# A change to a kernel

A Trainium2 kernel in raw Bass for eight cores. Each change is traced through the code before it is run; then its result is given, and at the end why.

## The inputs

From the reference program:

~~~python
kernel_name = 'mk_seq_postln_d1_jaxref_2048_8da6fa'
~~~

The reference program's inputs, by name, type and shape, before any split over the cores:

~~~text
L0_attn_x: float32 [8, 4096, 2048]
L0_attn_wq: float32 [2048, 2048]
L0_attn_wk: float32 [2048, 2048]
L0_attn_wv: float32 [2048, 2048]
L0_attn_wu: float32 [2048, 2048]
L0_attn_wo: float32 [2048, 2048]
L0_ffn_sim_matrix: float32 [2048, 16]
L0_ffn_gates: float32 [16]
L0_ffn_q_proj: float32 [16, 2048, 128]
L0_ffn_k_proj: float32 [16, 2048, 128]
L0_ffn_v_proj: float32 [16, 2048, 128]
L0_ffn_o_proj: float32 [16, 128, 2048]
~~~

## The kernel

This version passes the check below. Parts that the changes do not touch are left out, as marked.

~~~python
import contextlib
import math
import numpy as np
import ml_dtypes
import concourse.bass as bass
import concourse.mybir as mybir
from concourse.bass_utils import run_bass_kernel_spmd
F32 = mybir.dt.float32
BF16 = mybir.dt.bfloat16
AF = mybir.ActivationFunctionType
ALU = mybir.AluOpType
AX = mybir.AxisListType
L = 4096
D = 2048
NCH = 16
NH = 16
E = 16
NT = 32
ISC = 1.0 / math.sqrt(128.0)
NEG = -1.0e9
def fmap(ap):
    return ap.rearrange("(j p) n -> p j n", p=128)
def build_program():
    nc = bass.Bass("TRN2", target_bir_lowering=False,
                   dynamic_dma_scratch_size=16384)
    x_fm = nc.dram_tensor("x_fm", [D, L], F32, kind="ExternalInput").ap()
    wT = {k: nc.dram_tensor(k, [D, D], F32, kind="ExternalInput").ap()
          for k in ["wqT", "wkT", "wvT", "wuT", "woT"]}
    pallh = {k: nc.dram_tensor(k, [D, D], F32, kind="ExternalInput").ap()
             for k in ["pallq", "pallk", "pallv"]}
    oproj_h = nc.dram_tensor("oprojh", [128, E, D], F32,
                             kind="ExternalInput").ap()
    sim_h = nc.dram_tensor("sim", [D, E], F32, kind="ExternalInput").ap()
    gates_h = nc.dram_tensor("gates", [E, 1], F32, kind="ExternalInput").ap()
    z_fm = nc.dram_tensor("z_fm", [D, L], F32, kind="ExternalOutput").ap()
    xbf_s = nc.dram_tensor("xbf_s", [8, 128, NCH, 512], BF16,
                           kind="Internal").ap()
    oub_s = nc.dram_tensor("oub_s", [8, 128, NH, 512], BF16,
                           kind="Internal").ap()
    ybf_s = nc.dram_tensor("ybf_s", [8, 128, NCH, 512], BF16,
                           kind="Internal").ap()
    y32_s = nc.dram_tensor("y32_s", [D, L], F32, kind="Internal").ap()
    w3_s = nc.dram_tensor("w3_s", [80, L], BF16, kind="Internal").ap()
# ... lines 44 to 51 left out
    for h in range(128):
        if h % 32 < E:
            selg_np[h, h % 32] = 1.0
    selg_h = nc.inline_tensor(selg_np, "c_selg").ap()
    bm_np = np.zeros((128, 128), dtype=np.float32)
    bm_np[16::32, :] = 1.0 / D
    bm_h = nc.inline_tensor(bm_np, "c_bm").ap()
    o1x128_h = nc.inline_tensor(np.ones((1, 128), dtype=np.float32),
                                "c_o1x128").ap()
    cv_h = nc.inline_tensor(
        np.broadcast_to(np.array([1e-5], np.float32), (128, 1)).copy(),
        "c_cv").ap()
    sel3_np = np.zeros((80, E, 128), dtype=ml_dtypes.bfloat16)
    for h in range(E):
        for part in range(3):
            sel3_np[32 * part + h, h, :] = 1.0
    sel3_h = nc.inline_tensor(sel3_np.reshape(80, E * 128), "c_sel3").ap()
    A = contextlib.ExitStack()
    with A:
        sem = lambda n: A.enter_context(nc.semaphore(n))
        A.enter_context(nc.sbuf_tensor("fence", [128, 106000], BF16))
        top = [16512]
        def at(name, shape, dt=F32, off=None):
            size = 4 if dt == F32 else 2
            for n in shape[1:]:
                size *= n
            size = (size + 31) // 32 * 32
            if off is None:
                off = top[0]
            top[0] = off + size
            return nc.alloc_sbuf_tensor_at(name, shape, dt, offset=off)
# ... lines 83 to 85 left out
        ones128 = at("ones128", [128, 128], BF16)
# ... lines 87 to 90 left out
        bm = at("bm", [128, 128])
# ... lines 92 to 103 left out
        top[0] = rt16_off + 1280
# ... lines 105 to 107 left out
        mid_off = ar0_off + 65536
# ... lines 109 to 159 left out
        top[0] = hi_off + 32768
        wstage = at("wstage", [128, 8, 128], BF16)
        accf1 = at("accf1", [128, 128])
        accf2 = at("accf2", [128, 128])
        assert top[0] <= top_off
        rstd = at("rstd", [128, 512], off=mid_off + 8192)
        aoN = at("aoN", [128, 512])
        invL = at("invL", [128, 512])
        a2 = at("a2", [128, 20, 512], off=ar1_off)
        waoT_0 = at("waoT_0", [128, E, 512], BF16)
        w3 = at("w3", [80, L], BF16)
        waoT_1 = at("waoT_1", [128, E, 512], BF16, off=hi_off)
        ys = at("ys", [128, 4, 512])
        asq = at("asq", [128, 2, 512], BF16)
        pt = at("pt", [128, 6, 512], BF16)
        m2 = at("m2", [128, 512], BF16)
        mx = at("mx", [128, 4, 8])
        negm = at("negm", [128, 4])
        sel3 = at("sel3", [80, E, 128], BF16)
        assert top[0] <= top_off
        with nc.psum_tensor("p0a", [1, 16], F32) as p0a, \
                nc.psum_tensor("p0b", [128, 16], F32) as p0b, \
                nc.psum_tensor("p0c", [128, 16], F32) as p0c:
            pass
        with nc.psum_tensor("pKV", [128, 1024], F32) as pKV, \
                nc.psum_tensor("pP", [128, 3, 1024], F32) as pP:
            pass
        with nc.psum_tensor("pN", [128, 2, 512], F32) as pN, \
                nc.psum_tensor("pQU", [128, 4, 512], F32) as pQU, \
                nc.psum_tensor("pO", [128, 2, 512], F32) as pO:
            pass
        with nc.psum_tensor("pX", [128, 4, 32], F32) as pX:
            pass
        with nc.psum_tensor("pBS", [128, 512], F32) as pBS:
            pass
        with nc.psum_tensor("pXw", [16, 512], F32) as pXw, \
                nc.psum_tensor("pR", [128, 512], F32) as pR, \
                nc.psum_tensor("pW", [128, 4, 512], F32) as pW, \
                nc.psum_tensor("pS1", [128, 512], F32) as pS1, \
                nc.psum_tensor("pS2", [128, 512], F32) as pS2:
            pass
        with nc.psum_tensor("pE0", [128, 1024], F32) as pE0, \
                nc.psum_tensor("pE1", [128, 1024], F32) as pE1, \
                nc.psum_tensor("pE2", [128, 1024], F32) as pE2, \
                nc.psum_tensor("pT3", [128, 512], BF16) as pT3:
            pass
        pPE = [pE1, pE2, pE0]
        with nc.psum_tensor("pAO", [128, 512], F32) as pAO, \
                nc.psum_tensor("pL", [128, 512], F32) as pL, \
                nc.psum_tensor("pO2", [128, 2, 512], F32) as pO2, \
                nc.psum_tensor("pSS", [128, 512], F32) as pSS, \
                nc.psum_tensor("pM", [128, 512], F32) as pM, \
                nc.psum_tensor("pS", [128, 2, 512], F32) as pS:
            pass
        def load_arena(e, arena, src, done):
            for g in range(4):
                e.dma_start(arena[:, 4 * g:4 * g + 4, :],
                            fmap(src)[:, 4 * g:4 * g + 4, :]
                            ).then_inc(done, 16)
# ... lines 219 to 222 left out
        def sp_setup(e):
            for dst, src in [
                    (selg[:], selg_h[:]), (bm[:], bm_h[:]),
                    (simn[:, :, 0:16],
                     sim_h.rearrange("(a p) b -> p a b", p=128)),
                    (sigG[:], gates_h.rearrange("e o -> o e")),
                    (o1x128[:], o1x128_h[:]), (constv[:], cv_h[:]),
                    (identb[:], identb_h[:]), (identf[:], identf_h[:]),
                    (causal[:], causal_h[:])]:
                e.dma_start(dst, src).then_inc(s_const, 16)
# ... lines 233 to 268 left out
        def ac_setup(e):
            e.wait_ge(s_const, 144)
            e.activation(sigG[:], sigG[:], AF.Exp,
                         scale=-1.0).then_inc(s_p0s, 1)
            e.wait_ge(s_p0p, 1)
            e.activation(simbc[0:1, :], p0a[:], AF.Sqrt).then_inc(s_p0s, 1)
        def pe_setup(e):
# ... lines 276 to 281 left out
            e.matmul(p0b[:], o1x128[:], simbc[0:1, :], start=True,
                     stop=True).then_inc(s_p0p, 1)
            e.matmul(p0c[:], o1x128[:], sigG[:], start=True,
                     stop=True).then_inc(s_p0p, 1)
            e.wait_ge(s_p0v, 8)
            for j in range(NCH):
# ... lines 288 to 291 left out
            e.matmul(p0b[:], o1x128[:], negcs[:], start=True,
                     stop=True).then_inc(s_p0p, 1)
            e.wait_ge(s_p0v, 12)
        s_kx = [sem(f"k0_and_x0_loaded{g}") for g in range(4)]
# ... lines 296 to 314 left out
        use_of = {ug: i for i, ug in enumerate(uses)}
        def load_half(e, dst, src, c0, g, done):
            e.dma_start(dst[:, 4 * g:4 * g + 4, :],
                        fmap(src)[:, 4 * g:4 * g + 4, c0:c0 + 1024]
                        ).then_inc(done, 16)
        def wait_x(e, q):
            if q == 0:
                return
            if q < 8:
                e.wait_ge(s_xa[q % 2], 64 * ((q + 1) // 2))
            else:
                e.wait_ge(s_xl[q % 2], 16 * ((q - 8) // 2 + 1))
        def wait_chunk_done(e, q):
            if q < 16:
                e.wait_ge(s_vp, 4 * q + 4)
            else:
                e.wait_ge(s_u, 8 * (q - 15))
        def po_kv(e):
            def load_x(q):
                if q >= 2:
                    wait_chunk_done(e, q - 2)
                    e.wait_ge(s_xst[q % 2], 16 * (q // 2))
                for g in range(4):
                    e.dma_start(xb[:, q % 2, 4 * g:4 * g + 4, :],
                                fmap(x_fm)[:, 4 * g:4 * g + 4,
                                           q * 512:(q + 1) * 512]
                                ).then_inc(s_xa[q % 2], 16)
# ... lines 342 to 375 left out
        def load_xb(e, q):
            t = q % 8
            wait_chunk_done(e, q - 2)
            if q < 10:
                e.wait_ge(s_xst[t % 2], 64)
            e.dma_start(xb[:, q % 2, :, :], xbf_s[t]
                        ).then_inc(s_xl[q % 2], 16)
        def sp_kv(e):
            for t in range(8):
                if t == 0:
                    for g in range(4):
                        e.wait_ge(s_kx[g], 32)
                else:
                    wait_x(e, t)
                e.dma_start(xbf_s[t], xb[:, t % 2, :, :]
                            ).then_inc(s_xst[t % 2], 16)
            for q in range(8, 17):
                load_xb(e, q)
        def pe_kv(e):
            def slot(kind, G):
                return pP[:, use_of[kind, G] % 3, :]
            def wait_slot(kind, G):
                u = use_of[kind, G]
                if u >= 3:
                    k0, G0 = uses[u - 3]
                    e.wait_ge(s_kev if k0 == "K" else s_vev, G0 + 1)
            def project(kind, G, j0, j1):
                w = (ar0a, ar0b, ar1a, ar1b)[2 * (G // 32) + (kind == "V")]
# ... lines 404 to 412 left out
                if j1 == NCH:
                    mm.then_inc(s_kp if kind == "K" else s_vp, 1)
            def kv(G):
                e.wait_ge(s_kev, G + 1)
# ... lines 417 to 450 left out
        def ac_kv(e):
            def cast_kv(p):
                e.wait_ge(s_kvmm, 32 * p + 32)
                e.activation(
                    KVb[:, 8 * p:8 * p + 8, :].rearrange("p a b -> p (a b)"),
                    pKV[:], AF.Copy).then_inc(s_kvb, 1)
            for G in range(64):
                if G == 33:
# ... lines 459 to 462 left out
                e.activation(ktm[:, G % 3, :], pP[:, use_of["K", G] % 3, :],
                             AF.Relu, scale=ISC).then_inc(s_kev, 1)
            cast_kv(1)
        def ve_kv(e):
            for G in range(64):
                e.wait_ge(s_vp, G + 1)
                if G >= 3:
                    e.wait_ge(s_kvmm, G - 2)
                e.tensor_copy(vtmr[:, G % 3, :],
                              pP[:, use_of["V", G] % 3, :]
                              ).then_inc(s_vev, 1)
# ... lines 474 to 483 left out
        def pe_qu(e):
            def o_product(hc, s):
                x = 8 * hc + s
                e.wait_ge(s_qev, x + 1)
                if x >= 2:
                    e.wait_ge(s_vb, x - 1)
                e.matmul(pO[:, s % 2, :], KVb[:, 8 * (hc // 8) + s, :],
                         qsb[:, s % 2, :], start=True,
                         stop=True).then_inc(s_o, 1)
            def norm(hc, s):
                x = 8 * hc + s
                e.wait_ge(s_osq, x + 1)
                if x >= 2:
                    e.wait_ge(s_iv, x - 1)
                else:
                    e.wait_ge(s_kvb, 2)
                e.matmul(pN[:, s % 2, :], ones128[:], osq[:, s % 2, :],
                         start=True, stop=True).then_inc(s_n, 1)
            for hc in range(16):
                wQ, wU = (ar0a, ar0b) if hc < 8 else (ar1a, ar1b)
# ... lines 504 to 509 left out
                for grp in range(16):
                    s = grp % 8
                    u = 16 * hc + grp
                    if u >= 4:
                        h0, g0 = (u - 4) // 16, (u - 4) % 16
                        e.wait_ge(s_qev if g0 < 8 else s_uev,
                                  8 * h0 + g0 % 8 + 1)
                    w = wQ if grp < 8 else wU
                    for j in range(NCH):
# ... lines 519 to 524 left out
                        elif j == 13 and 1 <= grp <= 8:
                            norm(hc, grp - 1)
                    mm.then_inc(s_q if grp < 8 else s_u, 1)
        def ac_qu(e):
            def relu(hc, s):
                x = 8 * hc + s
                e.wait_ge(s_q, x + 1)
                if x >= 2:
                    e.wait_ge(s_o, x - 1)
                e.activation(qsb[:, s % 2, :],
                             pQU[:, (16 * hc + s) % 4, :], AF.Relu,
                             scale=ISC).then_inc(s_qev, 1)
            def square(hc, s):
                x = 8 * hc + s
                e.wait_ge(s_o, x + 1)
                if x >= 2:
                    e.wait_ge(s_n, x - 1)
                e.activation(osq[:, s % 2, :], pO[:, s % 2, :],
                             AF.Square).then_inc(s_osq, 1)
            def inverse(hc, s):
                x = 8 * hc + s
                e.wait_ge(s_iv, x + 1)
                e.activation(inv[:, s % 2, :], inv[:, s % 2, :],
                             AF.Ln).then_inc(s_inv, 1)
                e.wait_ge(s_inv, 2 * x + 1)
                e.activation(inv[:, s % 2, :], inv[:, s % 2, :], AF.Exp,
                             scale=-0.5).then_inc(s_inv, 1)
            def silu(hc, s):
                x = 8 * hc + s
                e.wait_ge(s_u, x + 1)
                if x >= 2:
                    e.wait_ge(s_vo, x - 1)
                e.activation(uf[:, x % 2, :],
                             pQU[:, (16 * hc + 8 + s) % 4, :],
                             AF.Silu).then_inc(s_uev, 1)
# ... lines 560 to 570 left out
        def ve_qu(e):
            def clamp(hc, s):
                x = 8 * hc + s
                e.wait_ge(s_n, x + 1)
                e.tensor_scalar(inv[:, s % 2, :], pN[:, s % 2, :],
                                1.0 / 128.0, 1e-24, ALU.mult,
                                ALU.max).then_inc(s_iv, 1)
            def scale(hc, s):
                x = 8 * hc + s
                e.wait_ge(s_inv, 2 * x + 2)
                e.tensor_tensor(osb[:, s, :], pO[:, s % 2, :],
                                inv[:, s % 2, :],
                                ALU.mult).then_inc(s_vb, 1)
            def gate(hc, s):
                x = 8 * hc + s
                e.wait_ge(s_vb, x + 1)
                e.wait_ge(s_uev, x + 1)
                if x >= 4:
                    e.wait_ge(s_ost[x // 2 % 2], 16 * (x // 4))
                e.tensor_tensor(oust[:, x % 4, :], osb[:, s, :],
                                uf[:, x % 2, :], ALU.mult
                                ).then_inc(s_vo, 1)
# ... lines 593 to 599 left out
            def store(p):
                hc, s = p // 4, 2 * (p % 4)
                e.wait_ge(s_vo, 2 * p + 2)
                h = 8 * (hc // 8) + s
                e.dma_start(oub_s[hc % 8][:, h:h + 2, :],
                            oust[:, 2 * (p % 2):2 * (p % 2) + 2, :]
                            ).then_inc(s_ost[p % 2], 16)
# ... lines 607 to 641 left out
        NVU = 27
        WTE = 5
# ... lines 644 to 652 left out
        steps_before = [0]
# ... lines 654 to 657 left out
        def wait_y_stored(e, c):
            for g in range(4 * c, 4 * c + 4):
                e.wait_ge(s_ybs[g % 5], 32 * (g // 5 + 1))
# ... lines 661 to 691 left out
        def sp_first_ou(e):
            wait_chunk_done(e, 30)
            for i in range(2):
                e.wait_ge(s_ost[i], 16 * 18)
            e.dma_start(ou_0[:], oub_s[0]).then_inc(s_oul[0], 16)
        def sp_wo(e):
            def load_ou(c):
                if c == 1:
                    for i in range(2):
                        e.wait_ge(s_ost[i], 512)
                else:
                    e.wait_ge(s_wg, 16 * (c - 1))
                e.dma_start(ou[c % 2][:], oub_s[c]
                            ).then_inc(s_oul[c % 2], 16)
            def load_x(n):
                t, s = n // 16, n % 16
                if n >= 4:
                    e.wait_ge(s_av, n - 3)
                e.dma_start(
                    xs[:, n % 4, :],
                    x_fm[s * 128:(s + 1) * 128, t * 512:(t + 1) * 512]
                ).then_inc(s_xp[n % 4], 16)
            def store_y(m):
                c, p = m // 8, m % 8
                e.wait_ge(s_ln, 2 * m + 2)
                e.dma_start(
                    fmap(y32_s)[:, 2 * p:2 * p + 2,
                                c * 512:(c + 1) * 512],
                    abuf[:, (2 * m) % 20:(2 * m) % 20 + 2, :]
                ).then_inc(s_yst[m // 2 % 5], 16)
            def store_w(p):
                e.wait_ge(s_wte, 5 * p + 5)
                e.dma_start(w3_s[:, p * 512:(p + 1) * 512],
                            w3r[:]).then_inc(s_wts, 16)
# ... lines 726 to 742 left out
        def pe_wo(e):
# ... lines 744 to 765 left out
            def means(p):
                e.wait_ge(s_rc, p + 1)
                if p > 0:
                    e.wait_ge(s_mm1, 2 * p)
                e.matmul(pS1[:], bm[:], r128[:], start=True,
                         stop=True).then_inc(s_bm, 1)
                e.wait_ge(s_s2, p + 1)
                if p > 0:
                    e.wait_ge(s_wte, WTE * p)
                e.matmul(pBS[:], bm[:], s2c[:], start=True,
                         stop=True).then_inc(s_bs, 1)
            def ltrans(p):
                e.wait_ge(s_var, p + 1)
                for u in range(4):
                    us = slice(u * 128, (u + 1) * 128)
                    e.matmul(pX[:, u, 0:16], r128[:, us], selg[:],
                             start=True, stop=True)
                for u in range(4):
                    us = slice(u * 128, (u + 1) * 128)
                    mm = e.matmul(pX[:, u, 16:17], vb1[0:1, us],
                                  onesf[0:1, :], start=True, stop=True)
                mm.then_inc(s_tt, 1)
            def wtrans(p):
                e.wait_ge(s_vu, NVU * p + 27)
                for u in range(4):
                    mm = e.transpose(pXw[:, u * 128:(u + 1) * 128],
                                     wrt[:, 4 * p + u, :], identf[:])
                mm.then_inc(s_wtp, 1)
# ... lines 794 to 823 left out
        def ac_wo(e):
            def square(n):
                e.wait_ge(s_av, n + 1)
                if n >= 5:
                    e.wait_ge(s_st, (n - 5) // 4 + 1)
                e.activation(asq1[:, n % 5, :], abuf[:, n % 20, :],
                             AF.Square).then_inc(s_sq, 1)
            def square_sums(p):
                e.wait_ge(s_st, 4 * p + 4)
                if p > 0:
                    e.wait_ge(s_bs, p)
                e.activation(s2c[:], pS2[:], AF.Copy).then_inc(s_s2, 1)
            def mean(p):
                e.wait_ge(s_bm, p + 1)
                if p > 0:
                    e.wait_ge(s_ln, 16 * p)
                    e.wait_ge(s_var, p)
                e.activation(mu1[:], pS1[:], AF.Copy).then_inc(s_mm1, 1)
                e.activation(musq1[:], pS1[:],
                             AF.Square).then_inc(s_mm1, 1)
            def rsqrt(p):
                e.wait_ge(s_var, p + 1)
                e.activation(rs1[:], vb1[:], AF.Ln,
                             bias=constv[:, 0:1]).then_inc(s_rt, 1)
                e.wait_ge(s_rt, 2 * p + 1)
                e.activation(rs1[:], rs1[:], AF.Exp,
                             scale=-0.5).then_inc(s_rt, 1)
            def tokens(p):
                e.wait_ge(s_vu, NVU * p + 2)
                e.activation(rtk[:, 2, :], rtk[:, 0, :], AF.Ln,
                             bias=constv[:, 0:1]).then_inc(s_tk, 1)
                e.activation(rtk[:, 3, :], rtk[:, 1, :], AF.Ln,
                             scale=float(D)).then_inc(s_tk, 1)
                e.wait_ge(s_tk, 4 * p + 2)
                e.activation(rtk[:, 2, :], rtk[:, 2, :], AF.Exp,
                             scale=-0.5).then_inc(s_tk, 1)
                e.activation(rtk[:, 3, :], rtk[:, 3, :], AF.Exp,
                             scale=0.5).then_inc(s_tk, 1)
            def rexp(p):
                e.wait_ge(s_vu, NVU * p + 23)
                e.activation(rt16[:, 0, :], rt16[:, 3, :],
                             AF.Exp).then_inc(s_ex, 1)
# ... lines 866 to 888 left out
        def ve_wo(e):
            def add_res(n):
                e.wait_ge(s_wg, n + 1)
                e.wait_ge(s_xp[n % 4], 16 * (n // 4 + 1))
                if n >= 20:
                    g = n // 4
                    e.wait_ge(s_yst[g % 5], 32 * (g // 5))
                    e.wait_ge(s_ybs[g % 5], 32 * (g // 5))
                e.tensor_tensor(abuf[:, n % 20, :], pW[:, n % 4, :],
                                xs[:, n % 4, :], ALU.add).then_inc(s_av, 1)
            def variance(p):
                e.wait_ge(s_lg, 4 * p + 4)
                if p > 0:
                    e.wait_ge(s_tt, p)
                    e.wait_ge(s_rt, 2 * p)
                e.tensor_copy(r128[:], pR[:]).then_inc(s_rc, 1)
                e.wait_ge(s_mm1, 2 * p + 2)
                e.wait_ge(s_bs, p + 1)
                e.tensor_tensor(vb1[:], pBS[:], musq1[:],
                                ALU.subtract).then_inc(s_var, 1)
# ... lines 909 to 926 left out
            def tokens(p):
                e.wait_ge(s_tt, p + 1)
                v0 = pX[:, :, 16:17].rearrange("p a o -> p (a o)")
                e.tensor_copy(rtk[:, 0, :], v0).then_inc(s_vu, 1)
                e.tensor_single_scalar(rtk[:, 1, :], v0, 1e-36,
                                       ALU.max).then_inc(s_vu, 1)
# ... lines 933 to 994 left out
            def route2(p):
                n = NVU * p + 7
                e.wait_ge(s_ex, p + 1)
                e.reduce_sum(col(0), d3(0), axis=AX.X).then_inc(s_vu, 1)
                e.wait_ge(s_vu, n + 17)
                e.reciprocal(rtc[:, 0:4], rtc[:, 0:4]).then_inc(s_vu, 1)
                e.tensor_tensor(d3(2), d3(0), d3(1),
                                ALU.mult).then_inc(s_vu, 1)
                e.wait_ge(s_vu, n + 19)
                e.tensor_tensor(wrt[:, 4 * p:4 * p + 4, :], d3(2), bcc(0),
                                ALU.mult).then_inc(s_vu, 1)
# ... lines 1006 to 1060 left out
        s_mixs = sem("mix_step")
# ... lines 1062 to 1065 left out
        def wpart(pi, hf, j, nn):
            if pi == 0:
                return (ar1b, ar1a)[hf][:, j, nn * 512:(nn + 1) * 512]
            c0 = hf * 1024 + nn * 512
            return (arena0 if pi == 1 else arena1)[:, j, c0:c0 + 512]
        def po_mix(e):
            load_arena(e, arena0, pallh["pallk"], s_pk)
            e.wait_ge(s_pe, first_of[1])
            load_arena(e, arena1, pallh["pallv"], s_pv)
        def ac_mix(e):
            e.wait_ge(s_pe, first_of[2])
            e.wait_ge(s_t3, 8)
            for h in range(E):
                if h >= 3:
                    e.wait_ge(s_oc, stage_user[h] + 1)
                e.dma_start(ostg[stage_of[h]][:], oproj_h[:, h, :]
                            ).then_inc(s_op[stage_of[h]], 16)
        def sp_mix(e):
            for i in range(3, len(seq)):
                load_y(e, i)
        def steps_of_tile(pi, g):
            x = max(x for x, it in enumerate(items)
                    if it[1] == pi and it[2] == g)
            return steps_before[x + 1]
        def mix_item(e, x, between=None):
# ... lines 1091 to 1102 left out
            if x in trans_at:
                k = trans_at[x]
                src = qtm if k < 8 else ktm2
                e.wait_ge(s_mixs,
                          steps_of_tile(k // 8, 4 * (k % 8) + 3))
                if k > 0:
# ... lines 1109 to 1115 left out
            if x >= 3:
                e.wait_ge(s_mixs, steps_before[x - 3] + 1)
            for j in range(NCH):
                if j == 4 and between:
# ... lines 1120 to 1128 left out
        def pe_mix(e):
            for x in range(2, len(items)):
                mix_item(e, x)
        def mix(e, x):
# ... lines 1133 to 1144 left out
            if x > 0:
                e.wait_ge(s_mixs, n)
            e.tensor_tensor(
                wstage[:, :, :],
# ... lines 1149 to 1151 left out
                .broadcast_to([128, 8, 128]),
                ALU.mult).then_inc(s_mixs, 1)
            e.wait_ge(s_mixs, n + 1)
            e.reduce_sum(
                acc.rearrange("p (b o) -> p b o", o=1),
                wstage[:, :, :].rearrange("p a b -> p b a"),
                axis=AX.X).then_inc(s_mixs, 1)
            if hf:
                e.wait_ge(s_mixs, n + 2)
                e.tensor_tensor(accf2[:], accf2[:], part,
                                ALU.add).then_inc(s_mixs, 1)
                e.wait_ge(s_mixs, n + 3)
                e.tensor_copy(dst[:, g, :], accf2[:]).then_inc(s_mixs, 1)
            if pi == 2 and hf and g >= 16:
                h = g - 16
# ... lines 1167 to 1180 left out
        def ve_mix(e):
            for x in range(4, len(items)):
                mix(e, x)
        s_m2z = sem("shift_rows_zeroed")
        s_w3 = sem("w_rows_loaded")
# ... lines 1186 to 1188 left out
        s_mx = sem("block_max")
        s_nm = sem("negmax_ready")
        s_mt = sem("negmax_rows")
        s_hi = sem("shift_row_step")
        s_sT = sem("scores_t")
        s_exp = sem("probs_t")
        s_pva = sem("pv_accumulated")
        s_il = sem("inverse_sum_step")
        s_an = sem("ao_normalized")
        s_wa = sem("wao_pair_scaled")
        s_o2 = sem("out_block")
        s_vq = sem("out_block_added")
        s_sq2 = sem("out_block_squared")
        s_ss = sem("out_sumsq")
        s_rs = sem("out_rstd_step")
        s_vz = sem("ln2_step")
        s_zst = [sem(f"z_stored{i}") for i in range(10)]
        SLOTS = 16
        def waoT(c):
            return waoT_1 if c % 2 else waoT_0
        def c0(T):
            return 2 * T * (T + 1)
        def p1_slot(T, b):
            return b * 5 // (4 * (T + 1))
        def p2_slot(T, kb):
            return 6 + kb * 5 // (4 * (T + 1))
        def q_off(T, kb):
            return max(0, kb - 4 * T) * 128
        def spread(n):
            return [(j + 1) * 16 // (n + 1) for j in range(n)]
        WP = [2, 3, 4, 4, 3]
        wp0 = [0, 2, 5, 9, 13]
        norm_at = [2, 4, 6, 7, 8, 9, 10, 11]
        def sp_out(e):
            def load_y(n):
                if n >= 128:
                    return
                t, s = n // 16, n % 16
                if n >= 4:
                    e.wait_ge(s_vq, n - 3)
                e.dma_start(
                    ys[:, n % 4, :],
                    y32_s[s * 128:(s + 1) * 128, t * 512:(t + 1) * 512]
                ).then_inc(s_yl[n % 4], 16)
            e.wait_ge(s_wts, 128)
            e.wait_ge(s_pe, len(items))
            e.wait_ge(s_mixs, steps_before[-1])
            e.wait_ge(s_oc, 16)
            e.dma_start(w3[:], w3_s).then_inc(s_w3, 16)
            e.dma_start(sel3[:].rearrange("p a b -> p (a b)"),
                        sel3_h[:]).then_inc(s_w3, 16)
            for n in range(3):
                load_y(n)
            for T in range(9):
                for k in range(SLOTS):
                    if T > 0:
                        load_y(16 * (T - 1) + k + 3)
        def po_out(e):
            for c in range(8):
                for p in range(8):
                    m = 8 * c + p
                    e.wait_ge(s_vz, m + 1)
                    e.dma_start(
                        fmap(z_fm)[:, 2 * p:2 * p + 2,
                                   c * 512:(c + 1) * 512],
                        a2[:, (2 * m) % 20:(2 * m) % 20 + 2, :]
                    ).then_inc(s_zst[m % 10], 16)
            for i in range(10):
                e.wait_ge(s_zst[i], 16 * ((64 - i + 9) // 10))
        def pe_out(e):
            def wait_bank(T, k):
                prev, n1 = k - 2, 4 * (T + 1)
                if prev < 0:
                    if T > 0:
                        e.wait_ge(s_wa, 16 * T + prev + 1)
                elif prev < n1:
                    e.wait_ge(s_mx, c0(T) + prev + 1)
                else:
                    e.wait_ge(s_exp, c0(T) + prev - n1 + 1)
            def max_block(T, b):
                u, kb = b // (T + 1), b % (T + 1)
                i = 4 * T + u
                N = 512 if kb < T else (u + 1) * 128
# ... lines 1272 to 1274 left out
                mm = e.matmul(pS[:, b % 2, 0:N],
                              qfm[:, i * 128:(i + 1) * 128],
                              kfm[:, kb * 512:kb * 512 + N],
                              start=True, stop=(kb < T))
                if kb == T:
                    mm = e.matmul(pS[:, b % 2, N - 128:N], identb[:],
                                  causal[:], start=False, stop=True)
                mm.then_inc(s_s1, 1)
            def shift_rows(T):
                e.wait_ge(s_nm, T + 1)
                for u in range(4):
                    mm = e.matmul(pM[0:1, u * 128:(u + 1) * 128],
                                  negm[:, u:u + 1], identf[:],
                                  start=True, stop=True)
                mm.then_inc(s_mt, 1)
            def st_block(T, kb):
                n1 = 4 * (T + 1)
                q0 = q_off(T, kb)
                wait_bank(T, n1 + kb)
                if kb == 0:
                    e.wait_ge(s_hi, 2 * T + 2)
                dst = pS[:, (n1 + kb) % 2, :]
                e.matmul(dst[:, q0:512], kfm[:, kb * 128:(kb + 1) * 128],
                         qfm[:, T * 512 + q0:(T + 1) * 512],
                         start=True, stop=False)
                mm = e.matmul(dst[:, q0:512], ones128[:], m2[:, q0:512],
                              start=False, stop=(kb < 4 * T))
                if kb >= 4 * T:
                    mm = e.matmul(dst[:, q0:q0 + 128], causal[:],
                                  identb[:], start=False, stop=True)
                mm.then_inc(s_sT, 1)
            def pv_block(T, kb):
                idx = c0(T) + kb
                q0 = q_off(T, kb)
                last = kb == 4 * T + 3
                e.wait_ge(s_exp, idx + 1)
                if kb == 0 and T > 0:
                    e.wait_ge(s_an, T)
                elif kb == 0:
                    e.wait_ge(s_mixs, steps_before[-1])
                e.matmul(pL[:, q0:512], ones128[:], pt[:, idx % 6, q0:512],
                         start=(kb == 0), stop=last)
                e.matmul(pAO[:, q0:512], vtm[:, kb, :],
                         pt[:, idx % 6, q0:512], start=(kb == 0),
                         stop=last).then_inc(s_pva, 1)
            def w_bcast(T, ei):
                if ei < 2:
                    e.wait_ge(s_exp, c0(T + 1) + ei - 1)
                else:
                    e.wait_ge(s_wa, 16 * T + ei - 1)
                if T == 0 and ei == 0:
                    e.wait_ge(s_w3, 32)
                e.matmul(pS[:, ei % 2, :], sel3[:, ei, :],
                         w3[:, T * 512:(T + 1) * 512], start=True,
                         stop=True).then_inc(s_wb, 1)
            def p2_item(T, kb):
                if kb < 4 * T + 4:
                    st_block(T, kb)
                if kb >= 2:
                    pv_block(T, kb - 2)
            def sumsq(n):
                e.wait_ge(s_sq2, n + 1)
                if n % 16 == 0 and n > 0:
                    e.wait_ge(s_rs, 2 * (n // 16) - 1)
                e.matmul(pSS[:], ones128[:], asq[:, n % 2, :],
                         start=(n % 16 == 0),
                         stop=(n % 16 == 15)).then_inc(s_ss, 1)
            for T in range(9):
                n1 = 4 * (T + 1)
                for k in range(SLOTS):
                    b_items = [b for b in range(n1)
                               if T < 8 and p1_slot(T, b) == k]
                    k_items = [kb for kb in range(n1)
                               if T < 8 and p2_slot(T, kb) == k]
                    if T < 8 and k == 10:
                        k_items += [n1, n1 + 1]
                    w_items = []
                    if T < 8 and k >= 11:
                        w_items = [wp0[k - 11] + p for p in range(WP[k - 11])]
                    at_b, at_k = spread(len(b_items)), spread(len(k_items))
                    at_w = spread(len(w_items))
                    if T > 0:
# ... lines 1357 to 1362 left out
                    for ei in range(E):
                        if T > 0:
                            if k == 0:
                                e.wait_ge(s_wa, 16 * c + ei + 1)
                            mm = e.matmul(
                                pO2[:, n % 2, :],
                                arena0[:, ei, k * 128:(k + 1) * 128],
                                waoT(c)[:, ei, :],
                                start=(ei == 0), stop=(ei == E - 1))
                            if ei == E - 1:
                                mm.then_inc(s_o2, 1)
                        if T < 8 and k == 5 and ei == 7:
                            shift_rows(T)
                        for b, pos in zip(b_items, at_b):
                            if pos == ei:
                                max_block(T, b)
                        for kb, pos in zip(k_items, at_k):
                            if pos == ei:
                                p2_item(T, kb)
                        for wi, pos in zip(w_items, at_w):
                            if pos == ei:
                                w_bcast(T, wi)
                    if T > 0 and n > 0:
                        sumsq(n - 1)
            sumsq(127)
        def ve_out(e):
            def block_max(T, b):
                idx = c0(T) + b
                u, kb = b // (T + 1), b % (T + 1)
                N = 512 if kb < T else (u + 1) * 128
                e.wait_ge(s_s1, idx + 1)
                e.reduce_max(mx[:, u, kb:kb + 1], pS[:, b % 2, 0:N],
                             axis=AX.X).then_inc(s_mx, 1)
            def neg_max(T):
                e.wait_ge(s_mx, c0(T + 1))
                if T > 0:
                    e.wait_ge(s_mt, T)
                e.reduce_max(negm[:].rearrange("p (a o) -> p a o", o=1),
                             mx[:, :, 0:T + 1], axis=AX.X,
                             negate=True).then_inc(s_nm, 1)
            def shift_rows(T):
                e.wait_ge(s_mt, T + 1)
                if T == 0:
                    e.wait_ge(s_m2z, 1)
                e.tensor_copy(m2[0:1, :], pM[0:1, :]).then_inc(s_hi, 1)
                e.wait_ge(s_hi, 2 * T + 1)
                e.tensor_tensor(m2[32:33, :], pM[0:1, :], m2[0:1, :],
                                ALU.subtract).then_inc(s_hi, 1)
            def ao_norm(T):
                e.wait_ge(s_il, 2 * T + 2)
                e.tensor_tensor(aoN[:], pAO[:], invL[:],
                                ALU.mult).then_inc(s_an, 1)
                e.wait_ge(s_an, T + 1)
            def scale(T, ei):
                x = 16 * T + ei
                e.wait_ge(s_wb, x + 1)
                e.tensor_tensor(waoT(T)[:, ei, :], aoN[:],
                                pS[:, ei % 2, :],
                                ALU.mult).then_inc(s_wa, 1)
            def add_res(n):
                e.wait_ge(s_o2, n + 1)
                e.wait_ge(s_yl[n % 4], 16 * (n // 4 + 1))
                if n >= 20:
                    m = n // 2
                    e.wait_ge(s_zst[m % 10], 16 * (m // 10))
                e.tensor_tensor(a2[:, n % 20, :], pO2[:, n % 2, :],
                                ys[:, n % 4, :], ALU.add).then_inc(s_vq, 1)
            def norm(c, p):
                m = 8 * c + p
                ab = a2[:, (2 * m) % 20:(2 * m) % 20 + 2, :]
                if p == 0:
                    e.wait_ge(s_rs, 2 * c + 2)
                e.tensor_tensor(
                    ab, ab, rstd[:].rearrange("p (o n) -> p o n", o=1)
                    .broadcast_to([128, 2, 512]),
                    ALU.mult).then_inc(s_vz, 1)
            e.memset(m2[:], 0.0).then_inc(s_m2z, 1)
            for T in range(10):
                n1 = 4 * (T + 1)
                for k in range(SLOTS):
                    n = 16 * (T - 1) + k
                    if 1 <= n <= 128 and T > 0:
                        add_res(n - 1)
                    b_items = [b for b in range(n1)
                               if T < 8 and p1_slot(T, b) == k]
                    for b in b_items[:len(b_items) // 2]:
# ... lines 1449 to 1463 left out
        def ac_out(e):
            def probs(T, kb):
                idx, n1 = c0(T) + kb, 4 * (T + 1)
                q0 = q_off(T, kb)
                e.wait_ge(s_sT, idx + 1)
                if idx >= 6:
                    e.wait_ge(s_pva, idx - 5)
                e.activation(pt[:, idx % 6, q0:512],
                             pS[:, (n1 + kb) % 2, q0:512], AF.Exp,
                             scale=ISC).then_inc(s_exp, 1)
            def inv_sum(T):
                e.wait_ge(s_pva, c0(T + 1))
                if T > 0:
                    e.wait_ge(s_an, T)
                e.activation(invL[:], pL[:], AF.Ln).then_inc(s_il, 1)
                e.wait_ge(s_il, 2 * T + 1)
                e.activation(invL[:], invL[:], AF.Exp,
                             scale=-1.0).then_inc(s_il, 1)
            def square(n):
                e.wait_ge(s_vq, n + 1)
                if n >= 2:
                    e.wait_ge(s_ss, n - 1)
                e.activation(asq[:, n % 2, :], a2[:, n % 20, :],
                             AF.Square).then_inc(s_sq2, 1)
            def rsqrt(c):
                e.wait_ge(s_ss, 16 * c + 16)
                if c > 0:
                    e.wait_ge(s_vz, 8 * c)
                e.activation(rstd[:], pSS[:], AF.Ln, scale=1.0 / D,
                             bias=constv[:, 0:1]).then_inc(s_rs, 1)
                e.wait_ge(s_rs, 2 * c + 1)
                e.activation(rstd[:], rstd[:], AF.Exp,
                             scale=-0.5).then_inc(s_rs, 1)
            for T in range(10):
                n1 = 4 * (T + 1)
                for k in range(SLOTS):
                    n = 16 * (T - 1) + k
                    if 1 <= n <= 128 and T > 0:
                        square(n - 1)
                    if T >= 2 and k == 1:
                        rsqrt(T - 2)
                    for kb in range(n1):
                        if T < 8 and p2_slot(T, kb) == k:
                            probs(T, kb)
                    if T < 8 and k == 11:
                        inv_sum(T)
        block = A.enter_context(nc.Block())
        @block.tensor
        def _(e):
            pe_setup(e)
            pe_kv(e)
            pe_qu(e)
            pe_wo(e)
            pe_mix(e)
            pe_out(e)
        @block.vector
        def _(e):
            ve_setup(e)
            ve_kv(e)
            ve_qu(e)
            ve_wo(e)
            ve_mix(e)
            ve_out(e)
        @block.scalar
        def _(e):
            ac_setup(e)
            ac_kv(e)
            ac_qu(e)
            ac_wo(e)
            ac_mix(e)
            ac_out(e)
        @block.gpsimd
        def _(e):
            po_kv(e)
            po_wo(e)
            po_mix(e)
            po_out(e)
        @block.sync
        def _(e):
            sp_setup(e)
            sp_kv(e)
            sp_qu(e)
            sp_wo(e)
            sp_mix(e)
            sp_out(e)
    return nc
_NC_CACHE = {}
def _get_program():
    if "prog" not in _NC_CACHE:
        _NC_CACHE["prog"] = build_program()
    return _NC_CACHE["prog"]
# ... lines 1555 to 1579 left out
~~~

## The check

Each version is built for the chip and then run in the instruction-level simulator with its race detector on. The run must end, and the outputs must be finite and agree with the reference within bounds. A version can fail by a data race, a semaphore race, a deadlock, NaN or inf, wrong values, a read of memory that it has not written, or a refusal by the build. The simulator fills memory that was never written with NaN and refuses most reads of bytes that still belong to an earlier tile. The race detector takes semaphore waits and drains, with what follows from them, as order. Queue order serves between TensorE's matmuls and transposes, except in the row-tile case below; on another engine it does not order a compute instruction's write after an earlier compute instruction's read, whatever the distance. It also counts as data races, when nothing orders them, two engines on one PSUM bank and 32-partition quadrant, reads included; two matmuls from different row tiles of one tiling mode into one bank and quadrant; and two Pool instructions in which different Q7 cores both read or both write the same 16 partitions, the cores being counted from each operand's start partition. A wait on an engine's compute instruction covers its earlier compute instructions. Most reads of SBUF or PSUM bytes last written under another tensor's name are refused, padding included.

## Change 1, to the kernel above

~~~diff
--- before.py
+++ after.py
@@ -56,6 +56,9 @@
     bm_np = np.zeros((128, 128), dtype=np.float32)
     bm_np[16::32, :] = 1.0 / D
     bm_h = nc.inline_tensor(bm_np, "c_bm").ap()
+    lm_np = np.zeros((128, 128), dtype=np.float32)
+    lm_np[16::32, :] = 1.0
+    lm_h = nc.inline_tensor(lm_np, "c_lm").ap()
     o1x128_h = nc.inline_tensor(np.ones((1, 128), dtype=np.float32),
                                 "c_o1x128").ap()
     cv_h = nc.inline_tensor(
@@ -165,17 +168,20 @@
         rstd = at("rstd", [128, 512], off=mid_off + 8192)
         aoN = at("aoN", [128, 512])
         invL = at("invL", [128, 512])
+        sums = at("sums", [128, 512])
+        assert top[0] <= mid_off + 16384
         a2 = at("a2", [128, 20, 512], off=ar1_off)
         waoT_0 = at("waoT_0", [128, E, 512], BF16)
         w3 = at("w3", [80, L], BF16)
         waoT_1 = at("waoT_1", [128, E, 512], BF16, off=hi_off)
         ys = at("ys", [128, 4, 512])
-        asq = at("asq", [128, 2, 512], BF16)
+        asq = at("asq", [128, 4, 512], BF16)
         pt = at("pt", [128, 6, 512], BF16)
         m2 = at("m2", [128, 512], BF16)
         mx = at("mx", [128, 4, 8])
         negm = at("negm", [128, 4])
         sel3 = at("sel3", [80, E, 128], BF16)
+        lm = at("lm", [128, 128])
         assert top[0] <= top_off
         with nc.psum_tensor("p0a", [1, 16], F32) as p0a, \
                 nc.psum_tensor("p0b", [128, 16], F32) as p0b, \
@@ -1192,14 +1198,19 @@
         s_hi = sem("shift_row_step")
         s_sT = sem("scores_t")
         s_exp = sem("probs_t")
-        s_pva = sem("pv_accumulated")
+        s_lz = sem("sum_bank_zeroed")
+        s_lg4 = sem("probs_of_four_blocks_summed")
+        s_lc = sem("prob_sums_copied")
+        s_bl = sem("prob_sums_on_all_rows")
         s_il = sem("inverse_sum_step")
         s_an = sem("ao_normalized")
         s_wa = sem("wao_pair_scaled")
         s_o2 = sem("out_block")
         s_vq = sem("out_block_added")
         s_sq2 = sem("out_block_squared")
-        s_ss = sem("out_sumsq")
+        s_ss = sem("squares_of_four_out_blocks")
+        s_ssc = sem("out_square_sums_copied")
+        s_bq = sem("out_variance_on_all_rows")
         s_rs = sem("out_rstd_step")
         s_vz = sem("ln2_step")
         s_zst = [sem(f"z_stored{i}") for i in range(10)]
@@ -1235,6 +1246,7 @@
             e.wait_ge(s_mixs, steps_before[-1])
             e.wait_ge(s_oc, 16)
             e.dma_start(w3[:], w3_s).then_inc(s_w3, 16)
+            e.dma_start(lm[:], lm_h[:]).then_inc(s_w3, 16)
             e.dma_start(sel3[:].rearrange("p a b -> p (a b)"),
                         sel3_h[:]).then_inc(s_w3, 16)
             for n in range(3):
@@ -1282,6 +1294,8 @@
                 mm.then_inc(s_s1, 1)
             def shift_rows(T):
                 e.wait_ge(s_nm, T + 1)
+                if T > 1:
+                    e.wait_ge(s_rs, 2 * (T - 2) + 1)
                 for u in range(4):
                     mm = e.matmul(pM[0:1, u * 128:(u + 1) * 128],
                                   negm[:, u:u + 1], identf[:],
@@ -1312,33 +1326,64 @@
                     e.wait_ge(s_an, T)
                 elif kb == 0:
                     e.wait_ge(s_mixs, steps_before[-1])
-                e.matmul(pL[:, q0:512], ones128[:], pt[:, idx % 6, q0:512],
-                         start=(kb == 0), stop=last)
                 e.matmul(pAO[:, q0:512], vtm[:, kb, :],
                          pt[:, idx % 6, q0:512], start=(kb == 0),
-                         stop=last).then_inc(s_pva, 1)
+                         stop=last)
+                if kb % 4 == 3:
+                    if kb == 3:
+                        if T == 0:
+                            e.wait_ge(s_lz, 1)
+                        else:
+                            e.wait_ge(s_lc, T)
+                    for g in range(4):
+                        qg, r = q_off(T, kb - 3 + g), 32 * g if T else 0
+                        mm = e.matmul(
+                            pL[r:r + 32, qg:512], ones128[:, 0:32],
+                            pt[:, (idx - 3 + g) % 6, qg:512],
+                            start=(kb == 3 and (T > 0 or g == 0)),
+                            stop=last, skip_group_check=True)
+                    mm.then_inc(s_lg4, 1)
+            def sum_rows(T):
+                e.wait_ge(s_lc, T + 1)
+                e.wait_ge(s_hi, 2 * T + 2)
+                if T > 1:
+                    e.wait_ge(s_rs, 2 * (T - 1) - 1)
+                e.matmul(pM[:], lm[:], sums[:], start=True,
+                         stop=True).then_inc(s_bl, 1)
             def w_bcast(T, ei):
                 if ei < 2:
                     e.wait_ge(s_exp, c0(T + 1) + ei - 1)
                 else:
                     e.wait_ge(s_wa, 16 * T + ei - 1)
                 if T == 0 and ei == 0:
-                    e.wait_ge(s_w3, 32)
+                    e.wait_ge(s_w3, 48)
                 e.matmul(pS[:, ei % 2, :], sel3[:, ei, :],
                          w3[:, T * 512:(T + 1) * 512], start=True,
                          stop=True).then_inc(s_wb, 1)
             def p2_item(T, kb):
                 if kb < 4 * T + 4:
                     st_block(T, kb)
-                if kb >= 2:
+                if 2 <= kb < 4 * T + 6:
                     pv_block(T, kb - 2)
+                if kb == 4 * T + 6:
+                    sum_rows(T)
             def sumsq(n):
-                e.wait_ge(s_sq2, n + 1)
-                if n % 16 == 0 and n > 0:
-                    e.wait_ge(s_rs, 2 * (n // 16) - 1)
-                e.matmul(pSS[:], ones128[:], asq[:, n % 2, :],
-                         start=(n % 16 == 0),
-                         stop=(n % 16 == 15)).then_inc(s_ss, 1)
+                s = n % 16
+                if s % 4 == 3:
+                    e.wait_ge(s_sq2, n + 1)
+                    if s == 3 and n > 3:
+                        e.wait_ge(s_ssc, n // 16)
+                    for g in range(4):
+                        mm = e.matmul(
+                            pSS[32 * g:32 * g + 32, :], ones128[:, 0:32],
+                            asq[:, g, :], start=(s == 3), stop=(s == 15),
+                            skip_group_check=True)
+                    mm.then_inc(s_ss, 1)
+            def variance(c):
+                e.wait_ge(s_ssc, c + 1)
+                e.wait_ge(s_il, 2 * min(c + 2, 8) - 1)
+                e.matmul(pM[:], bm[:], sums[:], start=True,
+                         stop=True).then_inc(s_bq, 1)
             for T in range(9):
                 n1 = 4 * (T + 1)
                 for k in range(SLOTS):
@@ -1347,7 +1392,7 @@
                     k_items = [kb for kb in range(n1)
                                if T < 8 and p2_slot(T, kb) == k]
                     if T < 8 and k == 10:
-                        k_items += [n1, n1 + 1]
+                        k_items += [n1, n1 + 1, n1 + 2]
                     w_items = []
                     if T < 8 and k >= 11:
                         w_items = [wp0[k - 11] + p for p in range(WP[k - 11])]
@@ -1371,6 +1416,8 @@
                                 start=(ei == 0), stop=(ei == E - 1))
                             if ei == E - 1:
                                 mm.then_inc(s_o2, 1)
+                            if T > 1 and k == 1 and ei == 12:
+                                variance(c - 1)
                         if T < 8 and k == 5 and ei == 7:
                             shift_rows(T)
                         for b, pos in zip(b_items, at_b):
@@ -1385,6 +1432,7 @@
                     if T > 0 and n > 0:
                         sumsq(n - 1)
             sumsq(127)
+            variance(7)
         def ve_out(e):
             def block_max(T, b):
                 idx = c0(T) + b
@@ -1437,6 +1485,8 @@
                     .broadcast_to([128, 2, 512]),
                     ALU.mult).then_inc(s_vz, 1)
             e.memset(m2[:], 0.0).then_inc(s_m2z, 1)
+            e.wait_ge(s_mixs, steps_before[-1])
+            e.memset(pL[:], 0.0).then_inc(s_lz, 1)
             for T in range(10):
                 n1 = 4 * (T + 1)
                 for k in range(SLOTS):
@@ -1467,29 +1517,40 @@
                 q0 = q_off(T, kb)
                 e.wait_ge(s_sT, idx + 1)
                 if idx >= 6:
-                    e.wait_ge(s_pva, idx - 5)
+                    e.wait_ge(s_lg4, (idx - 6) // 4 + 1)
                 e.activation(pt[:, idx % 6, q0:512],
                              pS[:, (n1 + kb) % 2, q0:512], AF.Exp,
                              scale=ISC).then_inc(s_exp, 1)
             def inv_sum(T):
-                e.wait_ge(s_pva, c0(T + 1))
+                e.wait_ge(s_lg4, c0(T + 1) // 4)
+                if T > 1:
+                    e.wait_ge(s_bq, T - 1)
+                e.activation(sums[:], pL[:], AF.Copy).then_inc(s_lc, 1)
+                e.wait_ge(s_bl, T + 1)
                 if T > 0:
                     e.wait_ge(s_an, T)
-                e.activation(invL[:], pL[:], AF.Ln).then_inc(s_il, 1)
+                e.activation(invL[:], pM[:], AF.Ln).then_inc(s_il, 1)
                 e.wait_ge(s_il, 2 * T + 1)
                 e.activation(invL[:], invL[:], AF.Exp,
                              scale=-1.0).then_inc(s_il, 1)
             def square(n):
                 e.wait_ge(s_vq, n + 1)
-                if n >= 2:
-                    e.wait_ge(s_ss, n - 1)
-                e.activation(asq[:, n % 2, :], a2[:, n % 20, :],
+                if n >= 4:
+                    e.wait_ge(s_ss, n // 4)
+                e.activation(asq[:, n % 4, :], a2[:, n % 20, :],
                              AF.Square).then_inc(s_sq2, 1)
+            def square_sums(c):
+                e.wait_ge(s_ss, 4 * c + 4)
+                if c < 7:
+                    e.wait_ge(s_bl, c + 2)
+                else:
+                    e.wait_ge(s_bq, 7)
+                e.activation(sums[:], pSS[:], AF.Copy).then_inc(s_ssc, 1)
             def rsqrt(c):
-                e.wait_ge(s_ss, 16 * c + 16)
+                e.wait_ge(s_bq, c + 1)
                 if c > 0:
                     e.wait_ge(s_vz, 8 * c)
-                e.activation(rstd[:], pSS[:], AF.Ln, scale=1.0 / D,
+                e.activation(rstd[:], pM[:], AF.Ln,
                              bias=constv[:, 0:1]).then_inc(s_rs, 1)
                 e.wait_ge(s_rs, 2 * c + 1)
                 e.activation(rstd[:], rstd[:], AF.Exp,
@@ -1498,9 +1559,11 @@
                 n1 = 4 * (T + 1)
                 for k in range(SLOTS):
                     n = 16 * (T - 1) + k
+                    if T >= 2 and k == 1:
+                        square_sums(T - 2)
                     if 1 <= n <= 128 and T > 0:
                         square(n - 1)
-                    if T >= 2 and k == 1:
+                    if T >= 2 and k == (2 if T < 9 else 1):
                         rsqrt(T - 2)
                     for kb in range(n1):
                         if T < 8 and p2_slot(T, kb) == k:
~~~

### Trace

1. Hunks in order.
   - `lm_np`: an inline constant with ones on rows 16, 48, 80 and 112.
   - SBUF: `sums` (2048 B) after `invL`; `asq` goes from 2 to 4 slots; `lm` after `sel3`. Everything from `pt` to `sel3` therefore moves by 2048 B.
   - Semaphores: `s_pva` goes; `s_lz`, `s_lg4`, `s_lc`, `s_bl`, `s_ssc` and `s_bq` come; `s_ss` now counts groups of four.
   - `sp_out`: a third DMA on `s_w3`, waited at 48.
   - PE: `shift_rows` gains a wait on `s_rs`; `pv_block` sums `pt` in fours into 32-row pieces of `pL`; `sum_rows` and `variance` write `pM`; `sumsq` works in fours into `pSS`.
   - DVE: a wait on `s_mixs`, then `memset(pL)`, both placed after the `m2` memset.
   - ACT: `probs`, `inv_sum`, `square` and `rsqrt` change; `square_sums` is new.

2. The `pL` sums. `c0(T) = 2T(T+1)` is a multiple of 4, so groups align with index//4.
   - T=0: all four matmuls go to rows 0:32, only g=0 with `start`, at columns 0, 128, 256 and 384 onward. Rows 32:128 hold the memset zeros.
   - T=1, kb=3: `q_off(1, 0..3)` is 0, so each quadrant gets a full-width `start`. The last group adds from 0, 128, 256 and 384.
   - The Trainium skill's PSUM page states that `first_mm` clears bits per bank and 32-partition quadrant, so the four starts do not disturb each other.
   - `lm` picks one row from each quadrant, giving the full sum. All four pieces use K=128, one row tile. The values hold.

3. Can `probs` overwrite a `pt` slot still being read, or deadlock? Index 6 waits for `s_lg4` 1 (indices 0 to 3); index 10 waits for 2 (4 to 7). Slot idx-6 lies in group (idx-6)//4, so it is covered. That group ends at idx-3 at the latest, and PE issues it without needing `probs(idx)`: `st_block(idx)` only needs exp idx-2. For T=7 the last index is 143, which waits for 35, an earlier group. No cycle.

4. `memset(pL)` follows `e.wait_ge(s_mixs, steps_before[-1])`, so the mix reads of the earlier bank contents are finished. PE's first write waits on `s_lz`. The read of rows 32:128 at T=0 therefore finds bytes written as `pL`. Closed.

5. `pM` has three PE writers.
   - `shift_rows(1)` after `inv_sum(0)`'s Ln: PE has waited on `s_wa` in slot k=0, and `scale` follows `ao_norm`, which waits on `s_il`. Ordered.
   - `shift_rows(2)` waits for `s_rs` 1, but `variance(0)` comes at T=2, k=1, before k=5. Its Ln is at ACT k=2. Ordered, no cycle.
   - `sum_rows(T)` waits for `s_hi` 2T+2, so the DVE reads are over.
   - `variance(0)` waits for `s_il` 3, and `variance(6)` for 15. `variance(7)` waits for `s_ssc` 8, issued on ACT after `rsqrt(6)`.

6. `sums` is shared. `square_sums(0)` waits for `s_bl` 2; `inv_sum(2)` waits for `s_bq` 1; `square_sums(7)` waits for `s_bq` 7. Each new write follows the matmul that read the old data. `asq`: `square(4)` waits for `s_ss` 1, after squares 0 to 3 are consumed. `sumsq(19)` waits for `s_ssc` 1. For `variance(6)`, `sumsq(111)` is issued at T=8, k=0, before it. The slots at which `norm` runs are partly left out; nothing printed shows a cycle.

7. Space. `sums` ends at mid_off + 8192 + 4·2048 = mid_off + 16384, equal to the new assertion's bound. The high region ends at hi_off + 16384 + 8192 + 4096 + 6144 + 1024 + 128 + 32 + 4096 + 512 = hi_off + 40608. `top_off` is left out, so this bound cannot be decided here.

8. The shift also changes which mix buffers the new places cover. Mix: `wstage` at hi+32768..34816, `accf1` at 34816..35328, `accf2` at 35328..35840.
   - Before: `pt` at 26624..32768, `m2` at 32768..33792, so `m2` lay on `wstage`.
   - After: `asq` at 24576..28672, `pt` at 28672..34816, `m2` at 34816..35840. `m2` now lies exactly on `accf1` and `accf2`.

9. Is `e.memset(m2[:], 0.0).then_inc(s_m2z, 1)` ordered after the last reads of `accf2`? The end of a mix item with `hf` is `e.wait_ge(s_mixs, n + 3)`, then `e.tensor_copy(dst[:, g, :], accf2[:]).then_inc(s_mixs, 1)`. Waiting for n+3 covers the add, not the copy. In the loop the next item's `e.wait_ge(s_mixs, n)` covers it, but after the last item there is no next one.
   - `ve_mix` ends with its loop, and `ve_out` starts with the `m2` memset. The new `e.wait_ge(s_mixs, steps_before[-1])` stands after that memset.
   - With `m2` on `wstage`, the last reader was `reduce_sum`, covered by the wait for n+2; that explains why the old place needed no wait.
   - On the vector queue, order alone does not serve for a write after an earlier read. The Trainium skill's VectorE page likewise calls the drain between ops a start-to-start gap, not a visibility fence.

10. Could the left-out tail of `mix` (`h = g - 16` onward) wait on the copy? It is not shown. Its evident partners are `s_op` and `s_oc`: conversion of staged output weights, whose DMA waits on earlier `s_oc` counts. The printed partners do not cover the last item's copy. An explicit wait on the final `s_mixs` count there would close it, but no printed line needs one.

11. The rest of the overlay: `pt` slots 4 and 5 on `wstage` are first written by ACT after `s_sT`, behind `s_hi`, which follows the finished mix. `sel3` and `lm` are loaded after the final `s_mixs`, and `w_bcast` waits for 48 from three DMAs. These are safe.

12. Weighing: the arithmetic, the semaphore counts and the PSUM order hold. The likely failure is the moved `m2`: its zeroing writes `accf2`'s bytes while nothing printed orders it after the last `tensor_copy` that reads them. The detector should report this as a data race between two vector instructions. Hidden lines in `mix` and the unseen `top_off` leave some doubt.

Verdict before the run: it fails with a data race (chance of passing: 24 in 100).

### Result

The version failed with a data race.

~~~text
RaceCondition: Single-core race (core 0)
READ(lm_124) without proper synchronization with prior op WRITE(lm_124) that updates w_rows_loaded to 32, but this READ only waited on w_rows_loaded >= 0. The prior op is SDMA packets on HWDGE queue of SP (qSPDynamicHW) engines 0,1,2,3,4,5,6,7,8,9,10,11,12,13,14,15 (#362 on engine 0).
Prior Instruction I-33237 :  SP DMACopy out=[dt.float32@lm_124_set:[[128, 128], [1, 128]]] in=[dt.float32@c_lm_set:[[128, 128], [1, 128]]] queue=qSPDynamicHW mode=Copy oob_is_err=True cce_op=AluOpType.bypass single_packet=False ant_dge_precooked=True  update:S[w_rows_loaded]+=16
Current Instruction I-19504 :  PE Matmult out=[dt.float32@pM_set:[[512, 128], [1, 512]]] in=[dt.float32@sums_112_set:[[512, 128], [1, 512]], dt.float32@lm_124_set:[[128, 128], [1, 128]]] start_tensor_calc=True stop_tensor_calc=True tile_size=(128, 128) tile_position=(0, 0)  update:S[prob_sums_on_all_rows]++1
~~~

## Trying a fix

PE's `pM` matmul in `sum_rows(0)` reads `lm_124`. The SP DMA that writes it raises `w_rows_loaded` (`s_w3`) to 32; PE had waited only for >= 0. Step 11 missed that the wait for 48 is in `w_bcast`, slot 11, while the added `k_items` entry runs `sum_rows` in slot 10. PE needs all three loads, so 48, before this first use. The same entry hides a deadlock for T >= 1: `sum_rows` waits for `s_lc` before slot 10's last output matmul, while ACT reaches `inv_sum` in slot 11 only after `square`, whose `s_vq` likely needs that output block. Running `inv_sum` after slot 10's probabilities breaks the cycle and leaves PE's order alone. Step 9's unordered zeroing of `m2` needs the `s_mixs` wait first.

~~~diff
--- before.py
+++ after.py
@@ -1345,4 +1345,6 @@
                     mm.then_inc(s_lg4, 1)
             def sum_rows(T):
+                if T == 0:
+                    e.wait_ge(s_w3, 48)
                 e.wait_ge(s_lc, T + 1)
                 e.wait_ge(s_hi, 2 * T + 2)
@@ -1485,6 +1487,6 @@
                     .broadcast_to([128, 2, 512]),
                     ALU.mult).then_inc(s_vz, 1)
+            e.wait_ge(s_mixs, steps_before[-1])
             e.memset(m2[:], 0.0).then_inc(s_m2z, 1)
-            e.wait_ge(s_mixs, steps_before[-1])
             e.memset(pL[:], 0.0).then_inc(s_lz, 1)
             for T in range(10):
@@ -1569,5 +1571,5 @@
                         if T < 8 and p2_slot(T, kb) == k:
                             probs(T, kb)
-                    if T < 8 and k == 11:
+                    if T < 8 and k == 10:
                         inv_sum(T)
         block = A.enter_context(nc.Block())
~~~

The count 48 covers all three loads, which depend only on finished earlier phases. In slot 10 ACT has issued the last probabilities, so PE can finish the four-block sums, ACT can copy them, and `sum_rows` can answer without output block 10. The `m2` zeroing then follows every mix step. The remaining risk lies in left-out slot code, the lifetime of `bm`, or an overlay that the early stop hid. The printed waits form no other cycle, so a pass is likelier than not. Chance of passing: 77 in 100.

The patched version passed the check.

The pass confirms a cure, not just a quiet check; it was not run on a chip. No hunk was tested alone. "PE needs all three loads" is false: `sum_rows(0)` reads only `lm`, but 48 alone proves it landed. The `m2` "needs" rests on `mix` lines left out: the first run passed that memset without a report. Given up: ACT's `square(10)` before `inv_sum(1)`, and zeroing `m2` before the `s_mixs` wait.

## Why change 1 failed

The first of two rules decides the reported failure; the second concerns the deadlock that the early stop hid. Between this SP load and PE's read of it, the check takes only a semaphore wait, with what follows from it, as order, and the Trainium skill's DMA page agrees: only the full completion count says that the data has landed. With three loads on one semaphore, a smaller count does not say which of them have. A chip could read stale bytes; how often is not run.

Before the change there was no `lm`, and `w_bcast` waited for both loads ahead of its own reads.

The second rule concerns engines that run in order: a wait must not stand ahead of an instruction that the awaited count itself needs. Before the change PE waited for nothing from `inv_sum` in slot 10. It finished the slot's output block, and ACT's `square` could then run ahead of `inv_sum`. `sum_rows` put a wait for ACT in the middle of that slot, which closes the circle for T >= 1.

The trace in hindsight. The verdict was right, but by a wrong cause: steps 9 and 12 blamed the moved `m2` memset against `accf2`. In the failing run `sum_rows(0)` had waited for `s_hi` 2, which follows `s_m2z`, so the memset was already done and no race was reported on it. The line that orders it is not printed, likely in the left-out end of `mix`.

Step 11 is false where it says "`w_bcast` waits for 48 from three DMAs. These are safe", since that wait comes after the first read of `lm`. Step 12 is false: "The likely failure is the moved `m2`".

Step 6 is false where it says "nothing printed shows a cycle". For T=1, `spread(4)` puts `sum_rows(1)` at k=10, ei=12, where it waits for `s_lc` 2. ACT gives that count after `square(10)`, which needs `s_vq` 11 and so `s_o2` 11, and PE adds that one at ei=15. The failing run stopped at T=0, before this deadlock. The deadlock is therefore read from the code and no run showed it; it also takes `n` in `pe_out`, whose line is left out, to be the same `16 * (T - 1) + k` as on the other engines. In the patched version ACT copies the sums in slot 10, ahead of `square(10)`.

Step 10 rested on left-out lines and guessed at "evident partners". Step 7 left `top_off` open; the program was built and ran, so the space sufficed.

To carry over. When a change adds a DMA-loaded constant to a semaphore shared with other loads, find its first reader in issue order on each engine that reads it, and check that a wait for the full count is ordered ahead of this reader, not only ahead of a later one. When it adds a wait, check that the awaited count needs nothing that the waiting engine issues after that wait, in the same slot or later, directly or through another engine's order.
